# A change to a kernel

A Trainium2 kernel in raw Bass for eight cores. Each change is traced through the code before it is run; then its result is given, and at the end why.

## The inputs

From the reference program:

~~~python
kernel_name = 'mk_conv_preact_d2_conv_nchw96_61ad1a'
~~~

The reference program's inputs, by name, type and shape, before any split over the cores:

~~~text
x: float32 [2, 96, 96, 96]
L0_conv_W_in: float32 [96, 384]
L0_conv_b_in: float32 [384]
L0_conv_w_dw: float32 [192, 1, 3, 3]
L0_conv_b_dw: float32 [192]
L0_conv_A_log: float32 [768, 16]
L0_conv_Dp: float32 [768]
L0_conv_W_x: float32 [768, 38]
L0_conv_W_delta: float32 [6, 768]
L0_conv_b_delta: float32 [768]
L0_conv_ln_g: float32 [192]
L0_conv_ln_b: float32 [192]
L0_conv_W_out: float32 [192, 96]
L1_conv_xw: float32 [256, 96]
L1_conv_xb: float32 [256]
L1_conv_bcw: float32 [512, 96]
L1_conv_bcb: float32 [512]
L1_conv_dw: float32 [256, 96]
L1_conv_db: float32 [256]
L1_conv_yw: float32 [256, 256]
L1_conv_yb: float32 [256]
L1_conv_mw: float32 [256, 1024]
L1_conv_mb: float32 [256]
L1_conv_gw: float32 [256, 1024]
L1_conv_gb: float32 [256]
L1_conv_ow: float32 [96, 256]
L1_conv_ob: float32 [96]
~~~

## The kernel

This version passes the check below. Parts that the changes do not touch are left out, as marked.

~~~python
from contextlib import ExitStack
import concourse.bass as bass
from concourse import mybir
F32, F32R = mybir.dt.float32, mybir.dt.float32r
ALU = mybir.AluOpType
ACT = mybir.ActivationFunctionType
C, H, W = 96, 96, 96
L = H * W
D = 192
N = 16
EPS = 1e-5
BATCHES, CORES = 2, 8
QUARTERS = CORES // BATCHES
R4 = 4 * W
NR = L // R4
HH = H // 2
PW = W + 2
XR = 5
XB = (HH + 2) // XR
Z_EARLY = 3
SET_AT = {NR // 2 - 5: 0, NR // 2 - 2: 1}
T = 512
TB = T // 128
NCH = L // T
KT = 4 * D // 128
PAIRS = KT // 2
HALF = KT // 2
UC = 384
DTR, B0, C0, XC = 6, 32, 64, 80
LEAD = 7
DELTA_AT = {-1: 0, 2: 1, 4: 2, 6: 3, 8: 4, 10: 5}
def later(table, steps):
    return {at + steps: what for at, what in table.items()}
XDBL_AT, TURN_C_AT = {-4: 0}, {-3: 0}
ABS_EXP_AT, LOG_AT, FINISH_AT, DU_AT = (later(DELTA_AT, steps) for steps in (0, 1, 2, 3))
Y_OUT_AT = 1
STEPS = range(-N - LEAD - 1, (NCH + 1) * N)
ADD, TURN, STATS, RSTD, SHIFT, NORM, BACK, SCALE, GATE, OUT, RESIDUAL = 0, 0, 1, 1, 2, 2, 2, 3, 3, 4, 4
LATE = 0
LAST_LAG = RESIDUAL
IN_RING, N_RING, G_RING, LATE_RING = 4, 2, 3, 4
D_STEPS = (5, 7)
SC_RING = 8
H_RING, DBU_RING = 3, 3
LAT = 256
NPASS = LAT // 128
NDIR = 4
DIRS = (0, 2, 1, 3)
SW = 2 * R4
NS = L // SW
HRING, CRING = 6, 2
LQ = L // QUARTERS
PIECES = 6
TM = LQ // PIECES
YRING = 3
K_ID, K_REV, K_GM, K_MEAN, K_EPS, K_ONE = 0, 128, 256, 256 + C, 384 + C, 385 + C
K_END = K_ONE + 1
ARENA = 48000
IMAGE_PIECES = 6
FOLD_STEP = N - 1
ENGINES = 5
def vmamba_then_s6(nc, x, win, wdw, wdv, v192, wxp, alog, dp, wdel, wout, w1, b1, yw, yb, wt, bm, ow, ob, const, inner,
                   pick, out):
    ctx = ExitStack()
    with ctx:
        def sb(name, shape):
            return ctx.enter_context(nc.sbuf_tensor(name, shape, F32))
        def sem(name):
            return ctx.enter_context(nc.semaphore(name))
        u_d = nc.dram_tensor("u_d", [D, L], F32).ap()
        bc_d = nc.dram_tensor("bc_d", [2, N, T], F32).ap()
        z_d = nc.dram_tensor("z_d", [D, L], F32).ap()
        yf_d = nc.dram_tensor("yf_d", [D, L], F32).ap()
        yb_d = nc.dram_tensor("yb_d", [D, L], F32).ap()
        h_d = [nc.dram_tensor(f"h{ct}_d", [NDIR, 128, L], F32).ap() for ct in range(NPASS)]
        x1_d = nc.dram_tensor("x1_d", [2, C, L], F32).ap()
        mf_d = nc.dram_tensor("mf_d", [128, 8 * 2 * LAT], F32).ap()
        cst = sb("cst", [128, K_END])
        ident = cst[:, K_ID:K_ID + 128]
# ... lines 80 to 84 left out
        picked = ctx.enter_context(nc.sbuf_tensor("picked", [128, 2 * NDIR * PIECES], mybir.dt.uint32))
# ... lines 86 to 102 left out
        b1s = sb("b1s", [128, 8])
# ... lines 104 to 119 left out
        arena_at = nc.sbuf_base - 4 * ARENA
        def lay(at, sizes):
            out_ = []
            for n in sizes:
                out_.append(arena[:, at:at + n])
                at += n
            assert at <= ARENA, at
            return out_
        def part_at(name, at, shape):
            return nc.alloc_sbuf_tensor_at(name, shape, F32R, offset=arena_at + 4 * at).ap()
# ... lines 130 to 145 left out
        taps_hi, taps_lo = (part_at(f"taps_{i}", at_taps + i * 9 * 128, [C + 1, 9, 128]) for i in range(2))
        assert at_taps + 2 * 9 * 128 <= ARENA
        (dt, du, dbu, h, bb, ab, uu, ee, ww, ll, xd, ys, sc, f_wt, f_out) = lay(0, [
            2 * KT * T, 2 * KT * T, DBU_RING * KT * T, H_RING * KT * T, 4 * T, 2 * T, 2 * 4 * T,
            2 * T, 2 * T, 2 * T, T, PAIRS * T, SC_RING * UC, 2 * 2 * LAT, 2 * LAT])
        dt, du = (v.rearrange("p (q k t) -> p q k t", q=2, k=KT) for v in (dt, du))
        dbu = dbu.rearrange("p (q k t) -> p q k t", q=DBU_RING, k=KT)
        h = h.rearrange("p (q k t) -> p q k t", q=H_RING, k=KT)
        bb = bb.rearrange("p (q i t) -> p q i t", q=2, i=2)
        sc = sc.rearrange("p (q c) -> p q c", q=SC_RING)
        ab, ee, ww, ll = (v.rearrange("p (q t) -> p q t", q=2) for v in (ab, ee, ww, ll))
        uu = uu.rearrange("p (q j t) -> p q j t", q=2, j=4)
        ys = ys.rearrange("p (k t) -> p k t", k=PAIRS)
        f_wt = f_wt.rearrange("p (k m) -> p k m", k=2)
        (o_n, o_g, o_z) = lay(L, [N_RING * TB * D, G_RING * 2 * T, LATE_RING * 2 * T])
        (o_in,) = lay(27648, [IN_RING * 4 * T])
        o_in = o_in.rearrange("p (q i j t) -> p q i j t", q=IN_RING, i=2, j=2)
        o_n = o_n.rearrange("p (q b c) -> p q b c", q=N_RING, b=TB)
        o_g, o_z = (v.rearrange("p (q j t) -> p q j t", q=q, j=2) for v, q in ((o_g, G_RING), (o_z, LATE_RING)))
        second, l_0 = lay(0, [2 * L, 2 * L])
        l_av = [v.rearrange("p (i l) -> p i l", i=2) for v in (l_0, second)]
        l_a, l_v = (l_av[0][:, 0, :], l_av[1][:, 1, :]), (l_av[0][:, 1, :], l_av[1][:, 0, :])
        l_w, l_sg, l_t, l_h, l_cp, l_x = lay(4 * L, [8 * 128, 2 * R4, 2 * R4, HRING * SW, CRING * 2 * SW, 2 * R4])
        l_sg, l_t, l_x = (v.rearrange("p (q t) -> p q t", q=2) for v in (l_sg, l_t, l_x))
        l_h = l_h.rearrange("p (q t) -> p q t", q=HRING)
        l_cp = l_cp.rearrange("p (q i t) -> p q i t", q=CRING, i=2)
        l_w, l_x = l_w[0:C, :], l_x[0:C]
        PIECE, WEIGHTS = NDIR * TM, 8 * 2 * LAT
        at_first, at_tail = 2 * L, 4 * L + 8 * 128
        m_w, _, _, *early = lay(at_first, [WEIGHTS] * 3 + [PIECE] * 4)
        m_w = m_w.rearrange("p (k m) -> p k m", k=8)
        w_hi, w_lo = (part_at(f"w_{i}", at_first + (1 + i) * WEIGHTS, [128, 8, 2 * LAT]) for i in range(2))
        late = lay(0, [PIECE] * (PIECES + 2 * YRING - 4))
        *x_early, y_early = (v.rearrange("p (k t) -> p k t", k=NDIR) for v in early)
        late = [v.rearrange("p (k t) -> p k t", k=NDIR) for v in late]
        x_late, y0_late, y1_late = late[:PIECES - 3], late[PIECES - 3:PIECES - 3 + YRING - 1], late[-YRING:]
        m_x = [v[0:C] for v in (*x_early, *x_late)]
        m_y = [y_early, *y0_late], y1_late
        m_g, m_p = (v.rearrange("p (j t) -> p j t", j=2) for v in lay(at_tail, [2 * TM, 2 * TM]))
        at_y_hi, at_y_lo = at_tail + 4 * TM, len(late) * PIECE
        y_hi, y_lo = ([part_at(f"y_{i}_{q}", at + q * 2 * PIECE, [128, 2 * NDIR, TM]) for q in range(2)]
                      for i, at in enumerate((at_y_hi, at_y_lo)))
        assert at_y_hi + 4 * PIECE <= ARENA and at_y_lo + 4 * PIECE <= at_first
        c_weights = l_w[:, 3 * LAT:4 * LAT]
        x_hi, x_lo = (part_at(f"x_{i}", at_first + i * PIECE, [C, NDIR, TM]) for i in range(2))
        c_hi, c_lo = (part_at(f"c_{i}", at_first + 2 * PIECE + i * LAT, [C, LAT]) for i in range(2))
        assert 2 * PIECE + 2 * LAT <= WEIGHTS
        bank = [ctx.enter_context(nc.psum_tensor(f"bank{i}", [128, T], F32)) for i in range(8)]
        P, DA, Y, MIX = bank[0:2], bank[2:4], bank[4:7], bank[7]
        WB = bank[6:8]
        ZP = (bank[4:6], bank[6:8])
        TAP_GROUPS, TAP_BANKS = ((0, 4), (4, 8), (8, 9)), (bank[0], bank[1], bank[5])
# ... lines 198 to 268 left out
        post_sum = sem("post_sum")
        post_turned = sem("post_turned")
        post_stats = sem("post_stats")
        post_var = sem("post_var")
        post_ln = sem("post_ln")
        post_rstd = sem("post_rstd")
        post_shift = sem("post_shift")
        post_norm = sem("post_norm")
        post_back = sem("post_back")
        post_scaled = sem("post_scaled")
        post_gated = sem("post_gated")
        post_out = sem("post_out")
        x1_ready = sem("x1_ready")
        l1_weights_in = sem("l1_weights_in")
        l1_weights_scaled = sem("l1_weights_scaled")
        l1_bias_psum = sem("l1_bias_psum")
        l1_bias = sem("l1_bias")
        l1_zero = sem("l1_zero")
        l1_psum = sem("l1_psum")
        l1_gate = sem("l1_gate")
        l1_bgate = sem("l1_bgate")
        l1_v = sem("l1_v")
        l1_scanned = sem("l1_scanned")
        l1_columns_copied = sem("l1_columns_copied")
        l1_stored = [sem(f"l1_stored_{q}") for q in range(HRING)]
        x1_stored = sem("x1_stored")
        x1_columns_copied = sem("x1_columns_copied")
        x1_columns_stored = [sem(f"x1_columns_stored_{q}") for q in range(2)]
        merge_weights_in = sem("merge_weights_in")
        weight_high = sem("weight_high")
        weight_split = sem("weight_split")
        c_weight_high = sem("c_weight_high")
        c_weight_split = sem("c_weight_split")
        x1_high = sem("x1_high")
        x1_split = sem("x1_split")
        merge_in = [[sem(f"merge_in_{ct}_{p}") for p in range(PIECES)] for ct in range(NPASS)]
        merge_x1_in = [sem(f"merge_x1_in_{p}") for p in range(PIECES)]
        merge_c_psum = sem("merge_c_psum")
        merge_y = sem("merge_y")
        y_high = sem("y_high")
        y_split = sem("y_split")
        merge_psum = sem("merge_psum")
        merge_gate = sem("merge_gate")
# ... lines 312 to 315 left out
        def barrier(eng, index):
            eng.drain().then_inc(phase_done, 1)
            eng.wait_ge(phase_done, ENGINES * (index + 1))
        def wait(eng, semaphore, count):
            if count > 0:
                eng.wait_ge(semaphore, count)
        def is_state(g):
            return 0 <= g < NCH * N
        def piece(step, table):
            for m in (step // N + 1, (step + LEAD) // N + 1):
                if 0 <= m < NCH and step - (m - 1) * N in table:
                    return m, table[step - (m - 1) * N]
            return None
        def delta_bank(m, i):
            return DA[1] if m == 0 and i % 2 else MIX
        def u_of(m, pair):
            u = uu[:, m % 2]
            return (u[:, 0, :], u[:, 2, ::-1], u[:, 1, :])[pair].unsqueeze(1).broadcast_to([128, 2, T])
        def z_with(r):
            rest = NCH - Z_EARLY
            return range(Z_EARLY + rest * r // (NR // 2), Z_EARLY + rest * (r + 1) // (NR // 2))
        def conv_rows(r):
            return p_xp[:, 4 * r:4 * r + 6, :]
        def backward(v, s):
            return v[:, ::-1][:, s * SW:(s + 1) * SW]
        def columns(v, i, width, back=False):
            at = bass.ds(W - width - i * width if back else i * width, width)
            if len(v.shape) == 3:
                return v.rearrange("p i (h w) -> p i w h", w=W)[:, :, at, :]
            return v.rearrange("p (h w) -> p w h", w=W)[:, at, :]
# ... lines 346 to 357 left out
        def folded(c):
            return divmod(c - 1, NPASS + 1) if 1 <= c <= NDIR * (NPASS + 1) else None
        def in_slot(c):
            return IN_RING - 1 - c % IN_RING
        def turns(stages):
            for turn in range(NCH + LAST_LAG):
                for lag, stage in stages:
                    if 0 <= turn - lag < NCH:
                        stage(turn - lag)
        LOADS = 18
        block = ctx.enter_context(nc.Block())
        @block.sync
        def _(sp):
# ... lines 371 to 388 left out
            def store_z(c):
                at = bass.ds(c * T, T)
                sp.wait_ge(z_silu, 2 * (c + 1))
                sp.dma_start(z_d[0:128, at], p_z[:, c % 2, 0, :]).then_inc(z_stored[c % 2], 16)
                sp.dma_start(z_d[128:D, at], p_z[0:64, c % 2, 1, :]).then_inc(z_stored[c % 2], 16)
# ... lines 394 to 408 left out
            for r2 in range(NR // 4):
                for q in range(2):
# ... lines 411 to 413 left out
                    sp.wait_ge(silu_done, r + 1)
                    sp.dma_start(u_d[0:128, bass.ds(r * R4, R4)], p_us[:, q, :]).then_inc(u_stored[q], 16)
                    if r in SET_AT:
                        store_set(SET_AT[r])
            sp.wait_ge(sets_stored, 64)
            for q in range(2):
                sp.wait_ge(u_stored[q], 16 * NR // 4)
            for q in range(2):
                sp.wait_ge(z_stored[q], 32 * NCH // 2)
            barrier(sp, 0)
            def load_u(m):
                wait(sp, du_ready, KT * (m - 1))
                wait(sp, xdbl_psum, m - 1)
                wait(sp, d_added, 2 * (m - 1))
                u, fwd, bwd = uu[:, m % 2], bass.ds(m * T, T), bass.ds(L - T - m * T, T)
                for to, of in ((u[:, 0, :], u_d[0:128, fwd]), (u[0:64, 1, :], u_d[128:D, fwd]),
                               (u[:, 2, :], u_d[0:128, bwd]), (u[64:128, 3, :], u_d[128:D, bwd])):
                    sp.dma_start(to, of).then_inc(u_in[m % 2], 16)
            def store_b(m):
                sp.wait_ge(xdbl_copied, m + 1)
                sp.dma_start(bc_d[m % 2], xd[B0:B0 + N, :]).then_inc(B_stored, 16)
            def store_y(c):
                at = bass.ds(c * T, T)
                sp.wait_ge(y_copied, PAIRS * (c + 1))
                sp.dma_start(yf_d[0:128, at], ys[:, 0, :]).then_inc(y_stored, 16)
                sp.dma_start(yb_d[0:128, at], ys[:, 1, :]).then_inc(y_stored, 16)
                sp.dma_start(yf_d[128:D, at], ys[0:64, 2, :]).then_inc(y_stored, 16)
                sp.dma_start(yb_d[128:D, at], ys[64:128, 2, :]).then_inc(y_stored, 16)
            def spread_b(c, p):
                pair = c * (N // 2) + p
                sp.wait_ge(B_stored, 16 * (c + 1))
                wait(sp, dBu_ready, 4 * (pair - 1))
                sp.dma_start(bb[:, pair % 2, :, :], bc_d[c % 2, p * 2:p * 2 + 2, :].unsqueeze(0).broadcast_to([128, 2, T])) \
                    .then_inc(B_spread[pair % 2], 16)
            def load_merge_part(d):
                part = wt[d * LAT:(d + 1) * LAT, :].rearrange("(k p) m -> p k m", p=128)
                wait(sp, merge_bias_copied, d)
                sp.dma_start(f_wt, part).then_inc(merge_part_in, 16)
            def store_merge_part(d, ct):
                sp.wait_ge(merge_weight_copied, NPASS * d + ct + 1)
                sp.dma_start(mf_d[:, (2 * d + ct) * 2 * LAT:(2 * d + ct + 1) * 2 * LAT], f_out).then_inc(merge_weight_stored, 16)
# ... lines 455 to 471 left out
            def load_sums(c):
                at, q = bass.ds(post[c] * T, T), in_slot(c)
                wait(sp, post_turned, 2 * (c - IN_RING + 1))
                if post[c] in (0, NCH - 1):
                    sp.wait_ge(y_stored, 64 * NCH)
                back = bass.ds(L - T - post[c] * T, T)
                for i, (of, where) in enumerate(((yf_d, at), (yb_d, back))):
                    sp.dma_start(o_in[:, q, i, 0, :], of[0:128, where]).then_inc(post_in[q], 16)
                    sp.dma_start(o_in[0:64, q, i, 1, :], of[128:D, where]).then_inc(post_in[q], 16)
# ... lines 481 to 487 left out
            def load_later_sums(c):
                if c:
                    load_sums(c)
            def load_late(c):
                at, late = bass.ds(post[c] * T, T), c % LATE_RING
                wait(sp, post_gated, 2 * (c - LATE_RING + 1))
                sp.dma_start(o_z[:, late, 0, :], z_d[0:128, at]).then_inc(post_z_in[late], 16)
                sp.dma_start(o_z[0:64, late, 1, :], z_d[128:D, at]).then_inc(post_z_in[late], 16)
                sp.dma_start(xr[:, at], x[0, :, at]).then_inc(post_z_in[late], 16)
            turns([(ADD, load_later_sums), (LATE, load_late)])
            sp.dma_start(l_w, w1).then_inc(l1_weights_in, 16)
            barrier(sp, 2)
            sp.dma_start(x1_d[0], xr).then_inc(x1_stored, 16)
            for n, (ct, d, s) in enumerate(scans):
                for r in range(2 * n, 2 * n + 2) if n < NS else ():
                    sp.wait_ge(x1_columns_copied, r + 1)
                    sp.dma_start(x1_d[1, :, r * R4:(r + 1) * R4], l_x[:, r % 2, :]).then_inc(x1_columns_stored[r % 2], 16)
                sp.wait_ge(l1_scanned, n + 1)
                if n + 1 == first_half:
                    sp.wait_ge(merge_weight_stored, 16 * NPASS * NDIR)
                    sp.dma_start(m_w.rearrange("p k m -> p (k m)"), mf_d).then_inc(merge_weights_in, 16)
                sp.dma_start(h_d[ct][DIRS[d], :, s * SW:(s + 1) * SW], l_h[:, n % HRING, :]).then_inc(l1_stored[n % HRING], 16)
            for q in range(HRING):
                sp.wait_ge(l1_stored[q], len(scans) // HRING * 16)
            barrier(sp, 3)
            for m in range(PIECES):
# ... lines 514 to 518 left out
        def _(pool):
# ... lines 520 to 529 left out
            def times_u(m, pair):
                ks = slice(2 * pair, 2 * pair + 2)
                pool.wait_ge(dt_ready, KT * m + 2 * pair + 2)
                wait(pool, dBu_ready, 2 * N * (m - 1))
                pool.tensor_tensor(du[:, m % 2, ks, :], dt[:, m % 2, ks, :], u_of(m, pair), ALU.mult).then_inc(du_ready, 2)
            def keep_carry(g):
                n, slot = g % N, (g - 1) % H_RING
                last = h[:, slot:slot + 2, :, T - 1] if slot + 1 < H_RING else h[:, ::-2, :, T - 1]
                pool.wait_ge(scanned, KT * (g + 1))
                pool.tensor_copy(carry[:, n - 1:n + 1, :], last).then_inc(carry_kept, 2)
            def state(g):
                c, n = divmod(g, N)
                pair = g // 2
                if n % 2 == 0:
                    pool.wait_ge(B_spread[pair % 2], 16 * (pair // 2 + 1))
                b = bb[:, pair % 2, n % 2, :].unsqueeze(1).broadcast_to([128, HALF, T])
                for half in range(2):
                    ks = slice(half * HALF, (half + 1) * HALF)
                    pool.wait_ge(du_ready, KT * c + (half + 1) * HALF)
                    wait(pool, scanned, KT * (g - DBU_RING) + (half + 1) * HALF)
                    pool.tensor_tensor(dbu[:, g % DBU_RING, ks, :], du[:, c % 2, ks, :], b, ALU.mult).then_inc(dBu_ready, 1)
            for step in STEPS:
                if is_state(step - 1) and step % 2 == 0:
                    keep_carry(step - 1)
                if is_state(step + 1):
                    state(step + 1)
                if (made := piece(step, DU_AT)) and made[1] % 2:
                    times_u(made[0], made[1] // 2)
            barrier(pool, 1)
            def gate(c):
                pool.wait_ge(post_z_in[c % LATE_RING], 48 * (c // LATE_RING + 1))
                for j, n_ in halves:
                    pool.wait_ge(post_scaled, 2 * c + j + 1)
                    norm = o_g[0:n_, c % G_RING, j, :]
                    pool.tensor_tensor(norm, norm, o_z[0:n_, c % LATE_RING, j, :], ALU.mult).then_inc(post_gated, 1)
            turns([(GATE, gate)])
            barrier(pool, 2)
            for r in range(NR):
                wait(pool, x1_columns_stored[r % 2], 16 * (r // 2))
                pool.tensor_copy(l_x[:, r % 2, :].rearrange("p (w h) -> p w h", h=H), columns(xr, r, R4 // H)) \
                    .then_inc(x1_columns_copied, 1)
            rows_h = [of.rearrange("d m (q t) -> (d m q) t", t=TM) for of in h_d]
            rows_x = x1_d.rearrange("o c (q t) -> (o c q) t", t=TM)
            def gather(to, rows, column, arrived):
                numbers = bass.IndirectOffsetOnAxis(ap=picked[0:to.shape[0], column:column + 1], axis=0)
                pool.indirect_dma_start(to, None, rows, numbers).then_inc(arrived, 16)
            def gather_states(ct, s):
                wait(pool, y_split, 2 * NDIR * (s - YRING + 1))
                for k in range(NDIR):
                    gather(m_y[ct][s % YRING][:, k, :], rows_h[ct], s * NDIR + k, merge_in[ct][s])
            pool.wait_ge(l1_scanned, first_half)
            for q in range(HRING):
                pool.wait_ge(l1_stored[q], 16 * len(range(q, first_half, HRING)))
                wait(pool, x1_columns_stored[q % 2], 16 * (NR // 2))
            pool.wait_ge(x1_stored, 16)
            def gather_first_half(s):
                for d in range(NDIR):
                    gather(m_x[s][:, d, :], rows_x, (PIECES + s) * NDIR + d, merge_x1_in[s])
                gather_states(0, s)
            gather_first_half(0)
            barrier(pool, 3)
            gather_states(1, 0)
            for s in range(1, PIECES):
# ... lines 593 to 596 left out
        def _(act):
# ... lines 598 to 605 left out
            def group_std(i):
                act.wait_ge(group_psum, 2 * i + 2)
                act.activation(gn[:, 5:6], WB[0][0:C, 1:2], ACT.Sqrt, bias=eps[0:C, :]).then_inc(group_deviation, 1)
            group_std(0)
            act.preload_act_table(ACT.Silu)
# ... lines 611 to 614 left out
            act.activation(p_xp[0:C, HH + 1:H + 1, 1:W + 1], xr[:, HH * W:L].rearrange("c (h w) -> c h w", w=W), ACT.Identity,
                           scale=gn[:, 3:4], bias=gn[:, 4:5]).then_inc(padded_ready, 1)
            def silu_z(c):
                act.wait_ge(z_psum, c + 1)
                wait(act, z_stored[c % 2], 32 * (c // 2))
                for j, n_ in halves:
                    act.activation(p_z[0:n_, c % 2, j, :], ZP[c % 2][j][0:n_, :], ACT.Silu, bias=bzs[0:n_, j:j + 1]) \
                        .then_inc(z_silu, 1)
            def silu_set(set_):
                for half in range(2):
                    act.wait_ge(tap_added, set_ * 18 + 17 + half)
                    rows = p_ac[:, set_, half * HH // 2:(half + 1) * HH // 2, :]
                    act.activation(rows, rows, ACT.Silu, bias=vec[:, 7 - set_:8 - set_]).then_inc(sets_silu, 1)
            def high_rows(r):
                wait(act, conv_psum, r - 1)
                act.copy(x_rows_hi[r % 2], conv_rows(r)).then_inc(rows_high, 1)
            def copy_projection(i):
                act.wait_ge(projection_psum, i + 1)
                act.copy(p_x2[:, i // XB, i % XB * XR:(i % XB + 1) * XR, :],
                         bank[2 + i % 2][:, 0:XR * PW].rearrange("p (h w) -> p h w", w=PW)).then_inc(projection_copied, 1)
            for i in range(XB):
                copy_projection(i)
# ... lines 637 to 645 left out
            for r2 in range(NR // 4):
                for q in range(2):
# ... lines 648 to 652 left out
                    act.wait_ge(conv_psum, r2 * 2 + q + 1)
                    act.activation(p_us[:, q, :], bank[q][:, 0:R4], ACT.Silu, bias=vec[:, 6:7]).then_inc(silu_done, 1)
                    if r2 * 2 + q in SET_AT:
                        silu_set(SET_AT[r2 * 2 + q])
            barrier(act, 0)
            def copy_xdbl(m):
                act.wait_ge(xdbl_psum, m + 1)
                wait(act, delta_psum, KT * m)
                wait(act, B_stored, 16 * m)
                act.copy(xd[0:XC, :], MIX[0:XC, :]).then_inc(xdbl_copied, 1)
            def reverse_rest(m):
                act.wait_ge(u_in[m % 2], 64 * (m // 2 + 1))
                act.copy(uu[64:128, m % 2, 1, :], uu[64:128, m % 2, 3, ::-1]).then_inc(u_reversed, 1)
            def copy_c(m):
                act.wait_ge(C_turned_psum, m + 1)
                wait(act, y_scaled, TB * N * (m - 2))
                turned = MIX[:, 0:TB * C].rearrange("p (b n) -> p b n", b=TB)[:, :, C0:C0 + N]
                act.copy(cct[:, m % 3, :, :], turned).then_inc(C_turned, 1)
            def abs_of_delta(m, i):
                act.wait_ge(delta_psum, KT * m + i + 1)
                act.activation(ab[:, i % 2, :], delta_bank(m, i)[:, :], ACT.Abs).then_inc(abs_done, 1)
            def exp_of_abs(m, i):
                act.wait_ge(abs_done, KT * m + i + 1)
                act.activation(ee[:, i % 2, :], ab[:, i % 2, :], ACT.Exp, scale=-2.0).then_inc(exp_neg_done, 1)
            def minus_one_plus_exp(m, i):
                act.wait_ge(exp_neg_done, KT * m + i + 1)
                act.activation(ww[:, i % 2, :], ee[:, i % 2, :], ACT.Copy, bias=-1.0, scale=-1.0).then_inc(one_plus_exp, 1)
            def log_of_sum(m, i):
                act.wait_ge(one_plus_exp, KT * m + i + 1)
                act.activation(ll[:, i % 2, :], ww[:, i % 2, :], ACT.Ln, scale=-1.0).then_inc(ln_done, 1)
            def decay(g, k):
                c, n = divmod(g, N)
                act.wait_ge(dt_ready, KT * c + (KT if g == 0 else k + 1))
                wait(act, scanned, KT * g + k - 1)
                act.activation(DA[k % 2][:, :], dt[:, c % 2, k, :], ACT.Exp, scale=aneg[:, n * KT + k:n * KT + k + 1]) \
                    .then_inc(decay_ready, 1)
            def scale_block(g, b):
                c, n = divmod(g, N)
                use = TB * g + b
                if n == 0:
                    act.wait_ge(C_turned, c + 1)
                act.wait_ge(h_turned, use + 1)
                wait(act, y_added, use - SC_RING + 1)
                act.activation(sc[:, use % SC_RING, :], P[b % 2][:, 0:UC], ACT.Copy, scale=cct[:, c % 3, b, n:n + 1]) \
                    .then_inc(y_scaled, 1)
            def copy_y(c, pair):
                act.wait_ge(y_added, TB * N * (c + 1))
                act.wait_ge(d_added, 2 * (c + 1))
                wait(act, y_stored, 64 * c)
                act.copy(ys[:, pair, :], Y[pair][:, :]).then_inc(y_copied, 1)
            def copy_fold(c):
                d, ct = folded(c)
                if ct < NPASS:
                    act.wait_ge(merge_weight_psum, NPASS * d + ct + 1)
                    wait(act, merge_weight_stored, 16 * (NPASS * d + ct))
                    act.copy(f_out, MIX[:, :]).then_inc(merge_weight_copied, 1)
                else:
                    act.wait_ge(merge_bias_psum, d + 1)
                    act.copy(bsum[:, d, :], MIX[:, 0:4]).then_inc(merge_bias_copied, 1)
# ... lines 712 to 747 left out
            def one_over_deviation(c):
                act.wait_ge(post_var, TB * (c + 1))
                act.activation(rs[:, c % 2, :], tm[:, c % 2, :, 1], ACT.Ln, bias=eps).then_inc(post_ln, 1)
                act.wait_ge(post_ln, c + 1)
                act.activation(rs[:, c % 2, :], rs[:, c % 2, :], ACT.Exp, scale=-0.5).then_inc(post_rstd, 1)
            def normalise(c):
                act.wait_ge(post_shift, c + 1)
                wait(act, post_back, 2 * (c - N_RING + 1))
                for b in range(TB):
                    act.activation(o_n[:, c % N_RING, b, :], bank[c % 2 * 2 + b // 2][:, b % 2 * D:(b % 2 + 1) * D], ACT.Identity,
                                   bias=nm[:, c % 2, b:b + 1], scale=rs[:, c % 2, b:b + 1]).then_inc(post_norm, 1)
            def scale_norm(c):
                wait(act, post_out, c - G_RING + 1)
                for j, n_ in halves:
                    act.wait_ge(post_back, 2 * c + j + 1)
                    act.activation(o_g[0:n_, c % G_RING, j, :], bank[4 + j][0:n_, :], ACT.Identity,
                                   bias=vec[0:n_, 4 + j:5 + j], scale=vec[0:n_, 2 + j:3 + j]).then_inc(post_scaled, 1)
            turns([(NORM, normalise), (SCALE, scale_norm), (RSTD, one_over_deviation)])
            act.preload_act_table(ACT.Sqrt)
            barrier(act, 2)
            group_std(1)
            act.preload_act_table(ACT.Sigmoid)
            act.wait_ge(l1_bias, 1)
            def gates(ct, r):
                i, at = ct * NR + r, slice(r * R4, (r + 1) * R4)
                psum = bank[i % 2 * 3]
                act.wait_ge(l1_psum, 3 * i + 1)
                act.activation(l_a[ct][:, at], psum[:, 0:R4], ACT.Sigmoid, bias=nb1[:, ct:ct + 1], scale=-1.0)
                wait(act, l1_bgate, i - 1)
                act.activation(l_sg[:, i % 2, :], psum[:, 0:R4], ACT.Sigmoid, bias=b1s[:, ct:ct + 1]).then_inc(l1_gate, 1)
            def copy_columns(ct, d, s):
                n = copy_of[ct, d, s]
                act.wait_ge(l1_v, (ct + 1) * NR)
                act.wait_ge(l1_gate, (ct + 1) * NR)
                if n >= CRING:
                    act.wait_ge(l1_scanned, turn_of[copies[n - CRING]] + 1)
                act.copy(l_cp[:, n % CRING, :, :].rearrange("p i (w h) -> p i w h", h=H),
                         columns(l_av[ct], s, SW // H, d == 3)).then_inc(l1_columns_copied, 1)
            for r in range(NR):
                gates(0, r)
            gates(1, 0)
            gates(1, 1)
            for s in range(NS):
                copy_columns(0, 2, s)
                copy_columns(0, 3, s)
                for r in range(2 * s + 2, 2 * s + 4):
                    if r < NR:
                        gates(1, r)
            for s in range(NS):
                for d in (2, 3):
                    copy_columns(1, d, s)
# ... lines 799 to 803 left out
            def high_x(m):
                act.wait_ge(merge_x1_in[m], 16 * NDIR)
                wait(act, merge_c_psum, 2 * NDIR * m)
                act.copy(x_hi, m_x[m]).then_inc(x1_high, 1)
            high_x(0)
            barrier(act, 3)
            def high_part(m):
                wait(act, merge_psum, 4 * (m - 1))
                for n, (ct, k) in enumerate(parts):
                    act.wait_ge(merge_y, 2 * NDIR * m + n + 1)
                    act.copy(y_hi[m % 2][:, n, :], m_y[ct][m % YRING][:, k, :]).then_inc(y_high, 1)
# ... lines 815 to 826 left out
        def _(dve):
# ... lines 828 to 847 left out
            group_norm(0)
            dve.tensor_scalar(wzs[:, :], wz[:, :], gn[:, 3:4], None, ALU.mult).then_inc(z_weights, 1)
            dve.wait_ge(pads_zeroed, 1)
            dve.tensor_scalar(p_xp[0:C, 1:HH + 1, 1:W + 1], xr[:, 0:HH * W].rearrange("c (h w) -> c h w", w=W), gn[:, 3:4],
                              gn[:, 4:5], ALU.mult, ALU.add).then_inc(padded_ready, 1)
            dve.wait_ge(z_bias_psum, 1)
            dve.tensor_tensor(bzs[:, 0:1], WB[1][:, 0:1], vec[:, 0:1], ALU.add)
# ... lines 855 to 863 left out
            for set_ in range(2):
                dve.wait_ge(projection_copied, XB * (set_ + 1))
                for tap in range(9):
                    for half in range(2):
# ... lines 868 to 870 left out
                        if tap == 0:
                            dve.tensor_scalar(rows, moved, taps[:, set_, 0:1], None, ALU.mult).then_inc(tap_added, 1)
                        else:
                            dve.wait_ge(tap_added, set_ * 18 + (tap - 1) * 2 + half + 1)
# ... lines 875 to 893 left out
            def finish_softplus(m, i):
                item = KT * m + i
                dve.wait_ge(one_plus_exp, item + 1)
                dve.wait_ge(softplus_added, 3 * (item + 1))
                wait(dve, decay_ready, KT * N * (m - 1))
                wait(dve, du_ready, KT * (m - 1))
                dve.scalar_tensor_tensor(dt[:, m % 2, i, :], ww[:, i % 2, :], 1.0, delta_bank(m, i)[:, :], ALU.add, ALU.add) \
                    .then_inc(dt_ready, 1)
            def scan(g, k):
                n = g % N
                dve.wait_ge(decay_ready, KT * g + k + 1)
                dve.wait_ge(dBu_ready, 2 * g + k // HALF + 1)
                if k == 0:
                    wait(dve, h_turned, TB * (g - H_RING + 1))
                    wait(dve, carry_kept, (g - H_RING) // 2 * 2 + 2)
                dve.tensor_tensor_scan(h[:, g % H_RING, k, :], DA[k % 2][:, :], dbu[:, g % DBU_RING, k, :], carry[:, n, k:k + 1],
                                       ALU.mult, ALU.add).then_inc(scanned, 1)
            for g in STEPS:
                for k in range(KT):
# ... lines 913 to 917 left out
            def add_ways(c):
                q = in_slot(c)
                dve.wait_ge(post_in[q], 64 * (c // IN_RING + 1))
                for j, n_ in halves:
                    forward, backward_ = o_in[0:n_, q, 0, j, :], o_in[0:n_, q, 1, j, ::-1]
                    dve.tensor_tensor(forward, forward, backward_, ALU.add).then_inc(post_sum, 1)
            def token_statistics(c):
                q = c % 2
                for b in range(TB):
                    dve.wait_ge(post_turned, 2 * c + b // 2 + 1)
                    dve.bn_stats(st[:, b, :], bank[q * 2 + b // 2][:, b % 2 * D:(b % 2 + 1) * D]).then_inc(post_stats, 1)
                for b in range(TB):
                    dve.wait_ge(post_stats, TB * c + b + 1)
                    dve.bn_aggr(tm[:, q, b, :], st[:, b, :]).then_inc(post_var, 1)
            def shift(c):
                dve.wait_ge(post_rstd, c + 1)
                wait(dve, post_norm, TB * (c - 1))
                dve.scalar_tensor_tensor(nm[:, c % 2, :], tm[:, c % 2, :, 0], -1.0, rs[:, c % 2, :], ALU.mult, ALU.mult) \
                    .then_inc(post_shift, 1)
            def add_residual(c):
                x1 = xr[:, post[c] * T:(post[c] + 1) * T]
                dve.wait_ge(post_out, c + 1)
                dve.wait_ge(post_z_in[c % LATE_RING], 48 * (c // LATE_RING + 1))
                dve.tensor_tensor(x1, bank[6 + c % 2][0:C, :], x1, ALU.add).then_inc(x1_ready, 1)
            def statistics(c):
                dve.wait_ge(x1_ready, c + 1)
                dve.bn_stats(bnst[:, c * 6:(c + 1) * 6], xr[:, post[c] * T:(post[c] + 1) * T])
            turns([(SHIFT, shift), (ADD, add_ways), (STATS, token_statistics), (RESIDUAL, add_residual), (RESIDUAL, statistics)])
            barrier(dve, 2)
            group_norm(1)
            dve.wait_ge(l1_weights_in, 16)
            dve.tensor_scalar(l_w, l_w, gn[:, 3:4], None, ALU.mult).then_inc(l1_weights_scaled, 1)
            dve.wait_ge(l1_bias_psum, 1)
            dve.tensor_tensor(b1s[:, :], b1t[:, :], WB[1][:, 0:8], ALU.subtract)
            dve.drain()
            dve.tensor_scalar(nb1[:, :], b1s[:, 0:2], -1.0, None, ALU.mult).then_inc(l1_bias, 1)
            dve.memset(zero[:, :], 0.0).then_inc(l1_zero, 1)
            dve.wait_ge(l1_zero, 1)
            def inputs(ct, r):
                i, at = ct * NR + r, slice(r * R4, (r + 1) * R4)
                _, b_psum, x_psum = bank[i % 2 * 3:i % 2 * 3 + 3]
                dve.wait_ge(l1_gate, i + 1)
                dve.wait_ge(l1_psum, 3 * i + 2)
                dve.scalar_tensor_tensor(l_t[:, i % 2, :], b_psum[:, 0:R4], b1s[:, 4 + ct:5 + ct],
                                         l_sg[:, i % 2, :], ALU.add, ALU.mult).then_inc(l1_bgate, 1)
                dve.wait_ge(l1_bgate, i + 1)
                dve.wait_ge(l1_psum, 3 * i + 3)
                dve.scalar_tensor_tensor(l_v[ct][:, at], x_psum[:, 0:R4], b1s[:, 2 + ct:3 + ct],
                                         l_t[:, i % 2, :], ALU.add, ALU.mult).then_inc(l1_v, 1)
            def scan(ct, d, s):
                n, at = turn_of[ct, d, s], slice(s * SW, (s + 1) * SW)
                before = turn_of[ct, d, s - 1] if s else None
                wait(dve, l1_stored[n % HRING], 16 * (n // HRING))
                wait(dve, l1_scanned, max(n - 1, before + 1 if s else 0))
                start = l_h[:, before % HRING, SW - 1:SW] if s else zero[:, :]
                if d < 2:
                    dve.wait_ge(l1_v, ct * NR + 2 * (s + 1) if d == 0 else (ct + 1) * NR)
                    a, v = ((backward(w, s) if d else w[:, at]) for w in (l_a[ct], l_v[ct]))
                else:
                    c = copy_of[ct, d, s]
                    dve.wait_ge(l1_columns_copied, c + 1)
                    a, v = (l_cp[:, c % CRING, i, ::-1 if d == 3 else 1] for i in ((0, 1) if ct == 0 else (1, 0)))
                dve.tensor_tensor_scan(l_h[:, n % HRING, :], a, v, start, ALU.mult, ALU.add).then_inc(l1_scanned, 1)
            for s in range(NS):
                inputs(0, 2 * s)
                inputs(0, 2 * s + 1)
                scan(0, 0, s)
            dve.wait_ge(x1_stored, 16)
            dve.wait_ge(x1_columns_copied, NR)
            for s in range(NS):
                inputs(1, 2 * s)
# ... lines 989 to 997 left out
            for d in range(NDIR):
                wait(dve, merge_bias, d)
                dve.tensor_tensor(bmf[:, :], bsum[:, d, :], bmf[:, :] if d else bmt[:, :], ALU.add).then_inc(merge_bias, 1)
            for i in range(2 * NDIR):
                dve.wait_ge(weight_high, i + 1)
# ... lines 1003 to 1006 left out
            def low_x(m):
                dve.wait_ge(x1_high, m + 1)
                wait(dve, merge_c_psum, 2 * NDIR * m)
                dve.tensor_tensor(x_lo, m_x[m], x_hi.bitcast(F32), ALU.subtract).then_inc(x1_split, 1)
            low_x(0)
            barrier(dve, 3)
            def low_part(m, n):
                ct, k = parts[n]
                dve.wait_ge(y_high, 2 * NDIR * m + n + 1)
                dve.tensor_tensor(y_lo[m % 2][:, n, :], m_y[ct][m % YRING][:, k, :], y_hi[m % 2][:, n, :].bitcast(F32),
                                  ALU.subtract).then_inc(y_split, 1)
            def times_c(m):
                for n, (ct, k) in enumerate(parts):
                    y, use = m_y[ct][m % YRING][:, k, :], 2 * NDIR * m + n
                    dve.wait_ge(merge_in[ct][m], 16 * NDIR)
                    dve.wait_ge(merge_c_psum, use + 1)
                    dve.scalar_tensor_tensor(y, bank[5 + use % 3][:, 0:TM], b1s[:, 6 + ct:7 + ct], y,
                                             ALU.add, ALU.mult).then_inc(merge_y, 1)
                    if n >= 2:
                        low_part(m, n - 2)
                low_part(m, 2 * NDIR - 2)
                low_part(m, 2 * NDIR - 1)
            def close(m):
                dve.wait_ge(merge_out_psum, m + 1)
                x_ = m_x[m][:, 0, :]
                dve.scalar_tensor_tensor(x_, bank[4][0:C, 0:TM], obt[:, 0:1], x_, ALU.add, ALU.add).then_inc(merge_out, 1)
            times_c(0)
            for m in range(PIECES):
# ... lines 1035 to 1039 left out
                for j in range(2):
                    dve.wait_ge(merge_gate, 2 * m + j + 1)
                    dve.wait_ge(merge_psum, 4 * m + 2 * j + 2)
                    dve.scalar_tensor_tensor(m_p[:, j, :], bank[2 * j + 1][:, 0:TM], bmf[:, j:j + 1], m_g[:, j, :],
                                             ALU.add, ALU.mult).then_inc(merge_prod, 1)
            close(PIECES - 1)
            barrier(dve, 4)
        @block.tensor
        def _(pe):
            def group_norm(i):
                pe.wait_ge(stats_mean, i + 1)
                pe.matmul(WB[0][0:C, 0:1], gmask, mv[:, 0:1], start=True, stop=True).then_inc(group_psum, 1)
                pe.wait_ge(group_spread, i + 1)
                pe.matmul(WB[0][0:C, 1:2], gmask, gn[:, 2:3], start=True, stop=True).then_inc(group_psum, 1)
# ... lines 1054 to 1058 left out
            def spread_taps():
                pe.wait_ge(conv_weights_in, 48)
                pe.wait_ge(row_set, 1)
                for (first, last), to in zip(TAP_GROUPS, TAP_BANKS):
                    pe.matmul(to[0:C + 1, 0:(last - first) * 128], one_row[0:1, 0:C + 1],
                              tap_row[:, first:last, :].rearrange("p t d -> p (t d)"), start=True, stop=True) \
                        .then_inc(taps_spread, 1)
            def project_z(c):
                pe.wait_ge(z_bias, 1)
                pe.wait_ge(conv_weights_ready, 3)
                wait(pe, z_silu, 2 * (c - 1))
                at = slice(c * T, (c + 1) * T)
                pe.matmul(ZP[c % 2][0][:, :], wzs[:, 0:128], xr[:, at], start=True, stop=True)
                pe.matmul(ZP[c % 2][1][0:64, :], wzs[:, 128:D], xr[:, at], start=True, stop=True).then_inc(z_psum, 1)
# ... lines 1073 to 1109 left out
            def start_xdbl(m):
                wait(pe, dt_ready, KT * m)
                pe.wait_ge(u_in[m % 2], 64 * (m // 2 + 1))
                pe.matmul(MIX[0:XC, :], wx[:, 0, 0, :], uu[:, m % 2, 0, :], start=True, stop=False)
            def add_to_xdbl(m):
                pe.matmul(MIX[0:XC, :], wx[:, 0, 2, :], uu[:, m % 2, 2, ::-1], start=False, stop=False)
            def finish_xdbl(m):
                pe.wait_ge(u_reversed, m + 1)
                pe.matmul(MIX[0:XC, :], wx[:, 0, 1, :], uu[:, m % 2, 1, :], start=False, stop=True).then_inc(xdbl_psum, 1)
            def turn_c(m):
                pe.wait_ge(xdbl_copied, m + 1)
                for b in range(TB):
                    mm = pe.transpose(MIX[:, b * C:(b + 1) * C], xd[0:C, b * 128:(b + 1) * 128], cst[0:C, K_ID:K_ID + C])
                mm.then_inc(C_turned_psum, 1)
            def delta(m, i):
                pe.wait_ge(C_turned, m + 1)
                wait(pe, dt_ready, KT * m + i - (1 if m == 0 else 0))
                if i == 0:
                    folds_copied(m - 2)
                pe.matmul(delta_bank(m, i)[:, :], wdl[:, i * 128:(i + 1) * 128], xd[0:97, :], start=True, stop=True) \
                    .then_inc(delta_psum, 1)
            def start_fold(c):
                d, ct = folded(c)
                pe.wait_ge(yw_in, 16)
                pe.wait_ge(merge_part_in, 16 * (d + 1))
                pe.wait_ge(C_turned, min(c + 3, NCH))
                if ct < NPASS:
                    pe.matmul(MIX[:, :], f_yw[:, 0, ct * 128:ct * 128 + 128], f_wt[:, 0, :], start=True, stop=False)
            def finish_fold(c):
                d, ct = folded(c)
                if ct < NPASS:
                    pe.matmul(MIX[:, :], f_yw[:, 1, ct * 128:ct * 128 + 128], f_wt[:, 1, :], start=False, stop=True) \
                        .then_inc(merge_weight_psum, 1)
                else:
                    for i in range(4):
                        for j in range(2):
                            mm = pe.matmul(MIX[:, i:i + 1], f_wt[:, j, i * 128:(i + 1) * 128], ybt[:, j:j + 1],
                                           start=(j == 0), stop=(j == 1))
                    mm.then_inc(merge_bias_psum, 1)
            def folds_copied(c):
                if folded(c):
                    d, ct = folded(c)
                    wait(pe, merge_weight_copied, NPASS * d + min(ct + 1, NPASS))
                    wait(pe, merge_bias_copied, d + (ct == NPASS))
            def add_skip(c, j):
                pe.wait_ge(u_in[c % 2], 64 * (c // 2 + 1))
                n_ = halves[j][1]
                pe.matmul(Y[2 * j][0:n_, :], dg[0:n_, j, 0:n_], uu[0:n_, c % 2, j, :], start=False, stop=True, skip_group_check=True) \
                    .then_inc(d_added, 1)
            def add_to_delta(m, i, made, part):
                pe.wait_ge(made, KT * m + i + 1)
                pe.matmul(delta_bank(m, i)[:, :], ident, part[:, i % 2, :], start=False, stop=True, skip_group_check=True) \
                    .then_inc(softplus_added, 1)
            def turn(to, of, first):
                return pe.matmul(to, of, ident, start=first, stop=True, is_transpose=True, skip_group_check=True)
            def turn_h(g, b):
                pe.wait_ge(scanned, KT * (g + 1))
                wait(pe, y_scaled, TB * g + b - 1)
                at = slice(b * 128, (b + 1) * 128)
                for k in range(KT):
                    to = P[b % 2][:, k // 2 * 128:(k // 2 + 1) * 128]
                    mm = turn(to, h[:, g % H_RING, k, at], k == 0)
                mm.then_inc(h_turned, 1)
            def add_block(g, b):
                c, n = divmod(g, N)
                use = TB * g + b
                pe.wait_ge(y_scaled, use + 1)
                for pair in range(PAIRS):
                    if n == 0 and b == 0:
                        wait(pe, y_copied, PAIRS * (c - 1) + pair + 1 if c else 0)
                    mm = turn(Y[pair][:, b * 128:(b + 1) * 128], sc[:, use % SC_RING, pair * 128:(pair + 1) * 128],
                              n == 0 and b == 0)
                mm.then_inc(y_added, 1)
# ... lines 1183 to 1214 left out
            def over_channels(to, w, v):
                pe.matmul(to, w[0], v[:, 0, :], start=True, stop=False)
                return pe.matmul(to, w[1], v[0:64, 1, :], start=False, stop=True)
# ... lines 1218 to 1230 left out
            def turn_back(c):
                pe.wait_ge(post_norm, TB * (c + 1))
                wait(pe, post_scaled, 2 * c)
                for j, n_ in halves:
                    for b in range(TB):
                        mm = turn(bank[4 + j][0:n_, b * 128:(b + 1) * 128], o_n[:, c % N_RING, b, j * 128:j * 128 + n_], b == 0)
                    mm.then_inc(post_back, 1)
            def project_out(c):
                pe.wait_ge(post_gated, 2 * (c + 1))
                wait(pe, x1_ready, c - 1)
                over_channels(bank[6 + c % 2][0:C, :], w_out, o_g[:, c % G_RING]).then_inc(post_out, 1)
            turns([(OUT, project_out), (TURN, turn_sums), (BACK, turn_back)])
            barrier(pe, 2)
            group_norm(1)
            pe.wait_ge(l1_weights_scaled, 1)
            def gate_bias():
                for j in range(8):
                    mm = pe.matmul(WB[1][:, j:j + 1], l_w[:, j * 128:(j + 1) * 128], gn[:, 0:1], start=True, stop=True)
                mm.then_inc(l1_bias_psum, 1)
            for ct in range(NPASS):
                for r in range(NR):
                    i = ct * NR + r
                    if i == 2:
                        gate_bias()
                    wait(pe, l1_gate, i - 1)
                    wait(pe, l1_v, i - 1)
                    for j, part in enumerate((0, 2, 1)):
                        w = 2 * part + ct
                        pe.matmul(bank[i % 2 * 3 + j][:, 0:R4], l_w[:, w * 128:(w + 1) * 128],
                                  xr[:, r * R4:(r + 1) * R4], start=True, stop=True).then_inc(l1_psum, 1)
            barrier(pe, 3)
            pe.wait_ge(weight_split, 2 * NDIR)
            pe.wait_ge(c_weight_split, 1)
            def project_c(m, first, last):
                pe.wait_ge(x1_split, m + 1)
                for n in range(first, last):
                    ct, k = parts[n]
                    d, use = DIRS.index(k), 2 * NDIR * m + n
                    hi, lo = (w[:, ct * 128:(ct + 1) * 128] for w in (c_hi, c_lo))
                    xh, xl = (v[:, d, ::-1 if d % 2 else 1] for v in (x_hi, x_lo))
                    wait(pe, merge_y, use - 2)
                    for i, (w, x_) in enumerate(((hi, xh), (hi, xl), (lo, xh))):
                        mm = pe.matmul(bank[5 + use % 3][:, 0:TM], w, x_, start=(i == 0), stop=(i == 2))
                    mm.then_inc(merge_c_psum, 1)
            def mix(m, j):
                wait(pe, merge_prod if j % 2 else merge_gate, 2 * (m - 1) + j // 2 + 1)
                col = (LAT if j % 2 == 0 else 0) + (j // 2) * 128
                for n, (ct, k) in enumerate(parts):
                    hi, lo = (w[:, 2 * k + ct, col:col + 128] for w in (w_hi, w_lo))
                    yh, yl = y_hi[m % 2][:, n, :], y_lo[m % 2][:, n, :]
                    if j == 0:
                        pe.wait_ge(y_split, 2 * NDIR * m + n + 1)
                    for i, (w, y) in enumerate(((hi, yh), (hi, yl), (lo, yh))):
                        mm = pe.matmul(bank[j][:, 0:TM], w, y, start=(n + i == 0), stop=(n == 2 * NDIR - 1 and i == 2))
                mm.then_inc(merge_psum, 1)
            def project(m):
                pe.wait_ge(merge_prod, 2 * m + 2)
                wait(pe, merge_out, m)
                for j in range(2):
                    mm = pe.matmul(bank[4][0:C, 0:TM], owt[:, j, :], m_p[:, j, :], start=(j == 0), stop=(j == 1))
                mm.then_inc(merge_out_psum, 1)
# ... lines 1292 to 1302 left out
def kernel(**inputs):
# ... lines 1304 to 1309 left out
    def tiles(a, n):
        out = np.zeros((n * 128,), f)
        out[:a.shape[0]] = a
        return out.reshape(n, 128).T
# ... lines 1314 to 1372 left out
    args = [nc.dram_tensor(name, a.shape, _mybir.dt.from_np(a.dtype), kind="ExternalInput").ap()
            for name, a in feeds[0].items()]
    y = nc.dram_tensor("out_0", (1, C, LQ), F32, kind="ExternalOutput").ap()
# ... lines 1376 to 1380 left out
~~~

## The check

Each version is built for the chip and then run in the instruction-level simulator with its race detector on. The run must end, and the outputs must be finite and agree with the reference within bounds. A version can fail by a data race, a semaphore race, a deadlock, NaN or inf, wrong values, a read of memory that it has not written, or a refusal by the build. The simulator fills memory that was never written with NaN and refuses most reads of bytes that still belong to an earlier tile.

## Change 1, to the kernel above

~~~diff
--- before.py
+++ after.py
@@ -55,7 +55,7 @@
 YRING = 3
 K_ID, K_REV, K_GM, K_MEAN, K_EPS, K_ONE = 0, 128, 256, 256 + C, 384 + C, 385 + C
 K_END = K_ONE + 1
-ARENA = 48000
+ARENA = 48640
 IMAGE_PIECES = 6
 FOLD_STEP = N - 1
 ENGINES = 5
@@ -165,8 +165,8 @@
         second, l_0 = lay(0, [2 * L, 2 * L])
         l_av = [v.rearrange("p (i l) -> p i l", i=2) for v in (l_0, second)]
         l_a, l_v = (l_av[0][:, 0, :], l_av[1][:, 1, :]), (l_av[0][:, 1, :], l_av[1][:, 0, :])
-        l_w, l_sg, l_t, l_h, l_cp, l_x = lay(4 * L, [8 * 128, 2 * R4, 2 * R4, HRING * SW, CRING * 2 * SW, 2 * R4])
-        l_sg, l_t, l_x = (v.rearrange("p (q t) -> p q t", q=2) for v in (l_sg, l_t, l_x))
+        l_w, l_sg, l_t, l_h, l_cp, l_x, l_b = lay(4 * L, [8 * 128, 2 * R4, 2 * R4, HRING * SW, CRING * 2 * SW, 2 * R4, 2 * R4])
+        l_sg, l_t, l_x, l_b = (v.rearrange("p (q t) -> p q t", q=2) for v in (l_sg, l_t, l_x, l_b))
         l_h = l_h.rearrange("p (q t) -> p q t", q=HRING)
         l_cp = l_cp.rearrange("p (q i t) -> p q i t", q=CRING, i=2)
         l_w, l_x = l_w[0:C, :], l_x[0:C]
@@ -568,6 +568,10 @@
                 wait(pool, x1_columns_stored[r % 2], 16 * (r // 2))
                 pool.tensor_copy(l_x[:, r % 2, :].rearrange("p (w h) -> p w h", h=H), columns(xr, r, R4 // H)) \
                     .then_inc(x1_columns_copied, 1)
+            for i in range(NR, 2 * NR):
+                pool.wait_ge(l1_gate, i + 1)
+                pool.wait_ge(l1_v, i - 1)
+                pool.tensor_tensor(l_t[:, i % 2, :], l_b[:, i % 2, :], l_sg[:, i % 2, :], ALU.mult).then_inc(l1_bgate, 1)
             rows_h = [of.rearrange("d m (q t) -> (d m q) t", t=TM) for of in h_d]
             rows_x = x1_d.rearrange("o c (q t) -> (o c q) t", t=TM)
             def gather(to, rows, column, arrived):
@@ -774,6 +778,9 @@
                 act.wait_ge(l1_psum, 3 * i + 1)
                 act.activation(l_a[ct][:, at], psum[:, 0:R4], ACT.Sigmoid, bias=nb1[:, ct:ct + 1], scale=-1.0)
                 wait(act, l1_bgate, i - 1)
+                if ct == 1:
+                    act.wait_ge(l1_psum, 3 * i + 2)
+                    act.activation(l_b[:, i % 2, :], bank[i % 2 * 3 + 1][:, 0:R4], ACT.Identity, bias=b1s[:, 5:6])
                 act.activation(l_sg[:, i % 2, :], psum[:, 0:R4], ACT.Sigmoid, bias=b1s[:, ct:ct + 1]).then_inc(l1_gate, 1)
             def copy_columns(ct, d, s):
                 n = copy_of[ct, d, s]
@@ -956,10 +963,11 @@
             def inputs(ct, r):
                 i, at = ct * NR + r, slice(r * R4, (r + 1) * R4)
                 _, b_psum, x_psum = bank[i % 2 * 3:i % 2 * 3 + 3]
-                dve.wait_ge(l1_gate, i + 1)
-                dve.wait_ge(l1_psum, 3 * i + 2)
-                dve.scalar_tensor_tensor(l_t[:, i % 2, :], b_psum[:, 0:R4], b1s[:, 4 + ct:5 + ct],
-                                         l_sg[:, i % 2, :], ALU.add, ALU.mult).then_inc(l1_bgate, 1)
+                if ct == 0:
+                    dve.wait_ge(l1_gate, i + 1)
+                    dve.wait_ge(l1_psum, 3 * i + 2)
+                    dve.scalar_tensor_tensor(l_t[:, i % 2, :], b_psum[:, 0:R4], b1s[:, 4 + ct:5 + ct],
+                                             l_sg[:, i % 2, :], ALU.add, ALU.mult).then_inc(l1_bgate, 1)
                 dve.wait_ge(l1_bgate, i + 1)
                 dve.wait_ge(l1_psum, 3 * i + 3)
                 dve.scalar_tensor_tensor(l_v[ct][:, at], x_psum[:, 0:R4], b1s[:, 2 + ct:3 + ct],
~~~

### Trace

1. The diff, in order.
 - `ARENA` goes from 48000 to 48640 floats.
 - `lay(4 * L, ...)` gains `l_b`, 2*R4 floats with two slots.
 - Pool gains a loop for i in NR..2*NR-1, after the column copies. It waits on `l1_gate` and `l1_v`, writes `l_t`, reads `l_b` and `l_sg`, and increments `l1_bgate`.
 - ACT `gates`, for ct == 1, adds a wait on `l1_psum` 3i+2 and an Identity from bank `i % 2 * 3 + 1` into `l_b`, with bias `b1s[:, 5:6]`.
 - DVE `inputs` runs its `l_t` instruction, with its two waits, only for ct == 0.

2. Space inside the arena. R4 = 384, L = 9216, SW = 768. The list starts at 36864:
 - `l_w` ends at 37888, `l_sg` at 38656, `l_t` at 39424.
 - `l_h` (6*768) ends at 44032, `l_cp` (2*2*768) at 47104, `l_x` at 47872.
 - `l_b` ends at 48640.

 The assertion `at <= ARENA` holds with equality. The arena grows by 2560 bytes per partition, to 194560. The other SBUF tensors are partly in left-out lines, so the total cannot be formed. `arena_at` uses the same constant, so the parts stay at the same places in the arena.

3. Does anything else use floats 47872..48640 in this phase? The merge tail starts at 37888. `at_y_hi` is 39424, and 4*1536 more ends at 45568. The early gathers end at 36864. The printed phase 2 layouts end at 35840 and 17920, and barrier 2 separates them. No printed access overlaps `l_b`.

4. Operands. Pool's `tensor_tensor` has `l_t`, `l_b` and `l_sg`, all in SBUF, so the rule that GpSimd cannot touch PSUM is kept. ACT reads an fp32 PSUM bank and writes SBUF, which is legal. The bias `b1s[:, 5:6]` equals the former `4 + ct` at ct = 1. ACT waits on `l1_bias`, which is incremented after the drain that follows the write of `b1s`.

5. Bank reuse. ACT reads bank j = 1 after `l1_psum` reaches 3i+2. PE writes that bank again for i+2 only after `wait(pe, l1_gate, i + 1)`. That increment sits on the sigmoid behind the Identity in ACT's queue, and the Trainium skill states that ScalarE's queue is strict FIFO. While ACT reads bank j = 1, PE may write j = 2 and DVE may read j = 2, which are different banks. This closes.

6. Reuse of `l_b`, `l_sg` and `l_t` in the middle, at i = 30 with slot 0. ACT waits for `l1_bgate` 29. Increments 1..24 come from DVE and 25.. from Pool, so 29 needs Pool's item 28, the previous reader of slot 0. Pool waits for `l1_gate` 31 before it reads. It also waits for `l1_v` 29, meaning DVE has finished reading `l_t` slot 0 for item 28. DVE then waits for `l1_bgate` 31. The last item, 47, needs `l1_gate` 48, `l1_v` 46 and, in DVE, `l1_bgate` 48. Totals are 24 + 24 = 48, so the counts agree.

7. Could Pool's position deadlock? Its 24 column copies come first. Copy 22 needs `x1_columns_stored[0]` at 176, so SP must have stored r = 20, at n = 10, after `l1_scanned` 10. The printed DVE loop makes those scans from ct == 0 inputs, which still use DVE's own `l_t` instruction. DVE waits for `x1_columns_copied` 24 before ct == 1, and Pool supplies that before its new loop. Item 24 then needs `l1_gate` 25 and `l1_v` 23, neither of which depends on ct == 1 work by Pool. The gathers now queue after item 47, but no printed ct == 1 input waits on a gather. Some of DVE's scan loop is left out, but nothing printed forms a cycle.

8. The changeover of the incrementing engine at i = 23 and 24. DVE's last own increment is `inputs(0, 23)`, the 24th. It is followed by `dve.wait_ge(l1_bgate, i + 1)`, that is 24. Pool's first increment is for i = 24. Is Pool's first increment ordered after DVE's 24th? Pool waits for:
 - `l1_gate` 25, from ACT's `gates(1, 0)`. That waits for `l1_psum` 73 and 74 and `l1_bgate` 23.
 - `l1_v` 23, which is DVE's product for item 22.

 PE's matmuls for i = 24 wait for `l1_gate` 23 and `l1_v` 23. ACT's earlier `gates(0, 23)` waits for `l1_bgate` 22. The column copies reach back only to `l1_scanned` 10, hence inputs up to 19. No link reaches DVE's increment for item 23, since DVE issues that after its product for item 22.

9. The consequence, with values. Let `l1_v` = 23 and `l1_bgate` = 23, with DVE's item 23 `l_t` instruction still open. PE may fill the banks for item 24. ACT may finish `gates(1, 0)`, raising `l1_gate` to 25. Pool may finish item 24 and raise `l1_bgate` to 24. DVE's wait for 24 is then met by Pool's increment, although it stands for DVE's write of `l_t` slot 1. ACT's `gates(1, 1)`, i = 25, also waits for 24. It would pass and overwrite `l_sg` slot 1, which DVE item 23 still reads. In the old code DVE alone made these increments, in its strict FIFO order.

10. Does timing hide it? DVE's item 23 instruction is usually first, as the other path is three matmuls, three activations and a Pool instruction. That makes wrong data unlikely but supplies no ordering edge. The waits for 24 remain reachable by increments from two engines.

11. Weighing. Space, operands, banks and slot reuse after the changeover raise no demonstrated fault. The found fault is the unordered pair of `l1_bgate` increments, 24th by DVE and first by Pool, against the two waits for 24. The possible data overlap on `l_sg` follows only from that ambiguous wait. The forecast is that the race detector reports a semaphore race on `l1_bgate`. The residual doubt is whether the detector judges by possible order or only by the order run.

Verdict before the run: it fails with a semaphore race (chance of passing: 21 in 100).

### Result

The version failed with a semaphore race.

~~~text
SemaphoreRace: Pool (I-3811) increments semaphore 206:l1_bgate from 24 to 25 and is not ordered after DVE (I-22258)'s wait for it >= 24, which can be met by DVE (I-22256) (incremented it to 24) and also by this update: on hardware the wait may pass after either.
~~~

## Trying a fix

Steps 8 and 9 found this fault: Pool (I-3811) is item 24's `tensor_tensor`, I-22256 is item 23's `l_t` instruction, and I-22258 is DVE's following wait. Pool needs `l1_v` 24, whose increment follows both in DVE; `l1_v` 23 precedes both. That also settles ACT's wait for 24.

~~~diff
--- before.py
+++ after.py
@@ -571,5 +571,5 @@
             for i in range(NR, 2 * NR):
                 pool.wait_ge(l1_gate, i + 1)
-                pool.wait_ge(l1_v, i - 1)
+                pool.wait_ge(l1_v, max(i - 1, NR))
                 pool.tensor_tensor(l_t[:, i % 2, :], l_b[:, i % 2, :], l_sg[:, i % 2, :], ALU.mult).then_inc(l1_bgate, 1)
             rows_h = [of.rearrange("d m (q t) -> (d m q) t", t=TM) for of in h_d]
~~~

With `l1_v` 24, Pool's first increment follows DVE's 24th and DVE's wait for it. Items 25 to 47 keep their counts, and Pool's own increments follow one another. `inputs(0, 23)` needs no Pool item of the new loop, so no cycle forms. The semaphore totals and space are unchanged. The remaining risk is a fault hidden behind this one, perhaps in left-out scan lines; step 11's other checks make it small. Chance of passing: 92 in 100.

The patched version passed the check.

The run confirms that one raised wait removes the reported race without uncovering another; the patched version was not run on a chip. The patch cures the fault: only item 24 waits for more than before, since item 25 already needed `l1_v` 24. It gives up the possible overlap of Pool's item 24 with DVE's product for item 23. A separate semaphore for Pool's increments would be another place to mend.

## Why change 1 failed

The settled rule is that an increment which a wait did not count is safe when it is ordered after that wait or after the increments that the wait counted. Pool's first increment was ordered after neither. Before the change DVE alone incremented `l1_bgate`, in its FIFO order.

On a chip, an early Pool increment would let DVE read `l_t` before its own write has landed. The Trainium skill's Vector engine page says the DRAIN does not make that safe. Whether timing ever allows it is not run.

The trace in hindsight. Step 8 decided it: it found that no link reaches DVE's increment for item 23. Step 9's first half names the same pair as the message.

Step 9 is false where it says ACT's `gates(1, 1)` "would pass and overwrite `l_sg` slot 1, which DVE item 23 still reads". That call first waits for `l1_psum` 76, and PE's matmuls for i = 25 wait for `l1_v` 24, which is DVE's product for item 23. Step 11 repeats this as "the possible data overlap on `l_sg`". The data at risk is `l_t` slot 1. When ACT reaches its wait for 24, DVE's own 24 increments are already in, so no data hung on that wait, even before the patched version ordered Pool's increment after them.

Step 10's "three matmuls" is also off: Pool's item 24 needs `l1_psum` 74, which is two matmuls of i = 24. Step 6's "25.. from Pool" held in this run, but nothing ordered it until the patched version. Step 2's total and step 7's scan order rested on left-out lines. The message settles step 11's doubt: it objects although DVE was first here.

To carry over. When part of a loop's work moves to another engine but keeps its semaphore, check at the changeover, for each wait on the old engine's counts, whether the new engine's first increment is ordered after that wait or after the increments that it counts; matching totals do not show it.
